# A change to a kernel

A Trainium2 kernel in raw Bass. Each change is traced through the code before it is run; then its result is given, and at the end why.

## The inputs

The reference program's inputs, by name, type and shape:

~~~text
dense_ctx: float32 [512, 16]
ids: int32 [512, 32]
tbl_0: float32 [1250, 32]
tbl_1: float32 [125000, 32]
tbl_2: float32 [125000, 32]
tbl_3: float32 [125000, 32]
tbl_4: float32 [12500, 32]
tbl_5: float32 [12500, 32]
tbl_6: float32 [1250, 32]
tbl_7: float32 [1250, 32]
tbl_8: float32 [125000, 32]
tbl_9: float32 [12500, 32]
tbl_10: float32 [12500, 32]
tbl_11: float32 [125000, 32]
tbl_12: float32 [12500, 32]
tbl_13: float32 [1000, 32]
tbl_14: float32 [125000, 32]
tbl_15: float32 [1000, 32]
tbl_16: float32 [12500, 32]
tbl_17: float32 [125000, 32]
tbl_18: float32 [1000, 32]
tbl_19: float32 [12500, 32]
tbl_20: float32 [1000, 32]
tbl_21: float32 [1000, 32]
tbl_22: float32 [1000, 32]
tbl_23: float32 [1000, 32]
tbl_24: float32 [1250, 32]
tbl_25: float32 [1000, 32]
tbl_26: float32 [1250, 32]
tbl_27: float32 [1000, 32]
tbl_28: float32 [1000, 32]
tbl_29: float32 [1000, 32]
tbl_30: float32 [1250, 32]
tbl_31: float32 [1250, 32]
W_top1: float32 [272, 512]
b_top1: float32 [512]
W_top2: float32 [512, 256]
b_top2: float32 [256]
W_top3: float32 [256, 1]
L0_rec_filter_0: float32 [1, 1024, 128]
L0_rec_filter_1: float32 [1, 4096, 128]
~~~

## The kernel

This version passes the check below.

~~~python
from contextlib import ExitStack
import numpy as np
import concourse.bass as bass
from concourse import mybir
F32 = mybir.dt.float32
F32R = mybir.dt.float32r
I32 = mybir.dt.int32
U32 = mybir.dt.uint32
ALU = mybir.AluOpType
ACT = mybir.ActivationFunctionType
AX = mybir.AxisListType
B, F, D, N, DENSE = 512, 32, 32, 128, 16
TOP1, TOP2 = 512, 256
P = 128
BT = P // D
GB = 16
DT = P // GB
TILES = B // BT
TG = 4
GROUPS = TILES // TG
COLS = TG * P
KP = 5
SH = P // F
BANK = 512
HB = BANK // N
NK = F // HB
RING = 6
SLOTS = 3
BUFS = 3
LASTK = KP - 1
WHOLE = 2
SPLIT = KP - WHOLE
WARM_UP = 22
W1_LOADS = 4
ACT_BANKS = ((0, 1, 3, 5, 6),) * TG
DVE_BANKS = tuple(tuple(k for k in range(NK) if k not in a) for a in ACT_BANKS)
FOLD = F // 4
HALVES = 2
def signals(banks, g, u, k):
    if k < 0:
        g, u, k = (g, u - 1, k + NK) if u else (g.plus(-1), TG - 1, k + NK)
    return g.times(sum(map(len, banks)), sum(map(len, banks[:u])) + sum(x <= k for x in banks[u]))
class Group:
    def __init__(self, i, r):
        self.i, self.r = (i if 0 <= r < SLOTS else i + r // SLOTS), r % SLOTS
    def plus(self, n):
        return Group(self.i, self.r + n)
    def times(self, k, add=0):
        return self.i * (SLOTS * k) + (self.r * k + add)
    def uses(self, k):
        return self.i * k + k
def wait(engine, semaphore, value):
    if not isinstance(value, int) or value > 0:
        engine.wait_ge(semaphore, value)
def over_groups(engine, body):
    body(Group(0, 0), 0)
    body(Group(0, 1), 1)
    loops = (GROUPS - 2) // SLOTS - 1
    with engine.Fori(0, loops) as i:
        for r in range(2, 2 + SLOTS):
            body(Group(i, r), None)
    for g in range(2 + SLOTS * loops, GROUPS):
        body(Group(g // SLOTS, g % SLOTS), g)
LAST = Group((GROUPS - 1) // SLOTS, (GROUPS - 1) % SLOTS)
def tower(nc, ids, bounds, copy_of, ones_of_b, table, dense_t, w0a, w0b, w1, wt1, bt1, wt2, bt2, wt3, y):
    ctx = ExitStack()
    with ctx:
        def sb(name, shape, dt=F32):
            return ctx.enter_context(nc.sbuf_tensor(name, shape, dt))
        def sem(name):
            return ctx.enter_context(nc.semaphore(name))
        et = nc.dram_tensor("et_scratch", [2 * F, B * D], F32, kind="Internal").ap()
        ids_sb = sb("ids_sb", [P, TILES], I32)
        idf = sb("idf", [P, TILES])
        neg = sb("neg", [P, TILES])
        bounds_sb = sb("bounds_sb", [P, 3])
        rows = sb("rows", [P, TILES], U32)
        rows_now = sb("rows_now", [P, SLOTS, TG], U32)
        gat = sb("gat", [P, SLOTS, TG * D])
        es = sb("es", [P, SLOTS, TG, F])
        first = sb("first", [P, COLS])
        second = sb("second", [P, KP, COLS])
        z = sb("z", [P, KP, COLS])
        z_hi = sb("z_hi", [P, KP, COLS], F32R)
        z_lo = sb("z_lo", [P, KP, COLS], F32R)
        copy_sb = sb("copy_sb", [P, 2])
        c = sb("c", [P, COLS])
        c_hi = sb("c_hi", [P, SLOTS, COLS], F32R)
        c_lo = sb("c_lo", [P, SLOTS, COLS], F32R)
        w0_sum = sb("w0_sum", [P, KP, N])
        w0_hi = sb("w0_hi", [P, KP, N], F32R)
        w0_lo = sb("w0_lo", [P, KP, N], F32R)
        w1_hi = sb("w1_hi", [P, F, N], F32R)
        w1_lo = sb("w1_lo", [P, F, N], F32R)
        prod = sb("prod", [P, BUFS, F // 2, N, 2])
        csum = sb("csum", [P, SLOTS, N, TG])
        c1_parts = sb("c1_parts", [P, N, TG])
        c1 = sb("c1", [P, SLOTS, N])
        ones_b = sb("ones_b", [P, GB])
        h0 = sb("h0", [P, B])
        hd = sb("hd", [DENSE, B])
        wt1_sb = sb("wt1_sb", [P, 2, TOP1])
        wt1_d = sb("wt1_d", [DENSE, TOP1])
        bt1_sb = sb("bt1_sb", [P, TOP1 // P])
        wt2_sb = sb("wt2_sb", [P, TOP1 // P, TOP2])
        bt2_sb = sb("bt2_sb", [P, TOP2 // P])
        wt3_sb = sb("wt3_sb", [P, TOP2 // P])
        y_sb = sb("y_sb", [1, B])
        w1_raw, w0_raw = (prod[:, b, :, :, :].rearrange("p a n t -> p (a n t)").rearrange("p (h n) -> p h n", n=N)
                          for b in range(2))
        w0a_sb = w0_raw[:, 0:KP, :]
        w0b_sb = w0_raw[:, KP:2 * KP, :]
        a1 = z[:, 0:4, :]
        a1_hi, a1_lo = (x[:, 0:TOP1 // P * HB, :].rearrange("p (k h) n -> p k (h n)", h=HB) for x in (w1_hi, w1_lo))
        a2 = second[:, 0:2, :]
        wt2_hi, wt2_lo = (x[:, 0:2, :].rearrange("p a (k n) -> p (a k) n", n=TOP2) for x in (z_hi, z_lo))
        wt1_hi, wt1_lo = z_hi[:, 2, :], z_lo[:, 2, :]
        h1_hi, h1_lo = z_hi[:, 3, :], z_lo[:, 3, :]
        ps_y = ctx.enter_context(nc.psum_tensor("ps_y", [P, RING, BANK], F32))
        ps_c = ctx.enter_context(nc.psum_tensor("ps_c", [P, COLS], F32))
        ps_h1 = ctx.enter_context(nc.psum_tensor("ps_h1", [P, B], F32))
        ids_in = sem("ids_in")
        w0_in = sem("w0_in")
        w1_in = [sem(f"w1_in{n}") for n in range(W1_LOADS)]
        top_in = sem("top_in")
        rows_step = sem("rows_step")
        w_ready = sem("w_ready")
        w1_hi_ready = sem("w1_hi_ready")
        w0_step = sem("w0_step")
        ones_in = sem("ones_in")
        rows_staged = sem("rows_staged")
        pool_passed = sem("pool_passed")
        sp_passed = sem("sp_passed")
        gathered = [sem(f"gathered{s}") for s in range(SLOTS)]
        et_written = sem("et_written")
        pairs_in = [sem(f"pairs_in{k}") for k in range(KP)]
        es_ready = sem("es_ready")
        z_ready = sem("z_ready")
        z_hi_ready = sem("z_hi_ready")
        z_lo_ready = sem("z_lo_ready")
        l0_done = sem("l0_done")
        c_ready = sem("c_ready")
        c_hi_ready = sem("c_hi_ready")
        c_lo_ready = sem("c_lo_ready")
        first_c_hi = sem("first_c_hi")
        first_c = sem("first_c")
        first_c_lo = sem("first_c_lo")
        h0_done = sem("h0_done")
        y_ready = sem("y_ready")
        act_scaled = sem("act_scaled")
        dve_scaled = sem("dve_scaled")
        folded = sem("folded")
        reduced = sem("reduced")
        parts_rectified = sem("parts_rectified")
        c1_ready = sem("c1_ready")
        h1_done = sem("h1_done")
        h1_hi_ready = sem("h1_hi_ready")
        h1_lo_ready = sem("h1_lo_ready")
        top_hi_ready = sem("top_hi_ready")
        top_lo_ready = sem("top_lo_ready")
        a1_hi_ready = sem("a1_hi_ready")
        a1_ready = sem("a1_ready")
        a1_lo_ready = sem("a1_lo_ready")
        mm_top = sem("mm_top")
        act_top = sem("act_top")
        y_out = sem("y_out")
        block = ctx.enter_context(nc.Block())
        def buffer_of(g, u):
            return (TG * g.r + u) % BUFS
        def before(g, u, n=1):
            return (g, u - n) if u >= n else (g.plus(-1), u + TG - n)
        def bank_of(g, u, k):
            return (NK * (TG * g.r + u) + k) % RING
        free = [ps_y[:, bank_of(LAST, TG - 1, k), :] for k in range(NK - RING, NK)]
        ps_a1, ps_a2 = free[:TOP1 // P], free[TOP1 // P:]
        @block.sync
        def _(sp):
            sp.dma_start(ids_sb[:, :], ids).then_inc(ids_in, 16)
            sp.dma_start(bounds_sb[:, :], bounds).then_inc(ids_in, 16)
            sp.dma_start(w0a_sb, w0a).then_inc(w0_in, 16)
            sp.dma_start(w0b_sb, w0b).then_inc(w0_in, 16)
            sp.dma_start(copy_sb[:, :], copy_of).then_inc(w0_in, 16)
            sp.dma_start(ones_b[:, :], ones_of_b).then_inc(ones_in, 16)
            for n in range(W1_LOADS):
                fields = slice(n * F // W1_LOADS, (n + 1) * F // W1_LOADS)
                sp.dma_start(w1_raw[:, fields, :], w1[:, fields, :]).then_inc(w1_in[n], 16)
            def pairs(g):
                cols = g.times(COLS)
                sp.wait_ge(gathered[g.r], g.uses(16 * TG))
                sp.sem_inc(sp_passed, 1)
                for copy in range(2):
                    here = et[copy * F:(copy + 1) * F, bass.ds(cols, COLS)].rearrange("f (b c) -> b f c", b=BT)
                    sp.dma_start(here, gat[:, g.r, :]).then_inc(et_written, 16)
                sp.wait_ge(et_written, g.times(32, 32))
                sp.sem_inc(sp_passed, 1)
                wait(sp, z_ready, g.times(KP))
                sp.sem_inc(sp_passed, 1)
                row = B * D
                lead = et[0:1, bass.ds(cols, COLS)]
                def shifted(rows_on, step):
                    return bass.AP(tensor=lead.tensor, offset=lead.offset + rows_on * row,
                                   ap=[[row, F], [step, SH], [1, COLS]])
                sp.dma_start(first[:, :], shifted(0, 0)).then_inc(pairs_in[0], 16)
                for k in range(KP):
                    sp.dma_start(second[:, k, :], shifted(SH * k, row if k < LASTK else 0)).then_inc(pairs_in[k], 16)
            pairs(Group(0, 0))
            for g in range(1, SLOTS):
                pairs(Group(0, g))
            sp.dma_start(wt1_sb[:, :, :], wt1[0:2 * P, :].rearrange("(k p) n -> p k n", p=P)).then_inc(top_in, 16)
            sp.dma_start(wt1_d[:, :], wt1[2 * P:2 * P + DENSE, :]).then_inc(top_in, 16)
            sp.dma_start(wt2_sb[:, :, :], wt2.rearrange("(k p) n -> p k n", p=P)).then_inc(top_in, 16)
            sp.dma_start(wt3_sb[:, :], wt3).then_inc(top_in, 16)
            sp.dma_start(bt1_sb[:, :], bt1).then_inc(top_in, 16)
            sp.dma_start(bt2_sb[:, :], bt2).then_inc(top_in, 16)
            sp.dma_start(hd[:, :], dense_t).then_inc(top_in, 16)
            def body(g, number):
                if number is None or number + SLOTS < GROUPS:
                    pairs(g.plus(SLOTS))
            over_groups(sp, body)
            sp.wait_ge(act_top, 3)
            sp.dma_start(y, y_sb[:, :]).then_inc(y_out, 16)
            sp.wait_ge(y_out, 16)
        @block.gpsimd
        def _(pool):
            def gather(g, tiles):
                if 0 in tiles:
                    stage(g)
                for u in tiles:
                    pool.indirect_dma_start(
                        out=gat[:, g.r, u * D:(u + 1) * D], out_offset=None, in_=table,
                        in_offset=bass.IndirectOffsetOnAxis(ap=rows_now[:, g.r, u:u + 1], axis=0),
                    ).then_inc(gathered[g.r], 16)
            def stage(g):
                if not isinstance(g.i, int) or g.i > 0:
                    pool.wait_ge(es_ready, g.times(1, 1 - SLOTS))
                    pool.wait_ge(et_written, g.times(32, 32 * (1 - SLOTS)))
                nc.gpsimd.tensor_copy(rows_now[:, g.r, :], rows[:, bass.ds(g.times(TG), TG)]).then_inc(rows_staged, 1)
                pool.wait_ge(rows_staged, g.times(1, 1))
                pool.sem_inc(pool_passed, 1)
            def split_z(g, k):
                pool.wait_ge(z_hi_ready, g.times(SPLIT, k + 1 - WHOLE))
                wait(pool, l0_done, g.times(1))
                nc.gpsimd.tensor_tensor(z_lo[:, k, :], z[:, k, :], z_hi[:, k, :].bitcast(F32),
                                        ALU.subtract).then_inc(z_lo_ready, 1)
            def multiply(g, k):
                pool.wait_ge(pairs_in[k], g.times(32, 32) if k == 0 else g.times(16, 16))
                if k < WHOLE:
                    wait(pool, l0_done, g.times(1))
                else:
                    wait(pool, z_lo_ready, g.times(SPLIT, k + 1 - KP))
                nc.gpsimd.tensor_tensor(z[:, k, :], first[:, :], second[:, k, :], ALU.mult).then_inc(z_ready, 1)
            def fold(g, u):
                last_bank = 2 * FOLD // HB - 1
                pool.wait_ge(act_scaled, signals(ACT_BANKS, g, u, last_bank))
                pool.wait_ge(dve_scaled, signals(DVE_BANKS, g, u, last_bank))
                buf = buffer_of(g, u)
                low, high = prod[:, buf, 0:FOLD // 2, :, :], prod[:, buf, FOLD // 2:FOLD, :, :]
                nc.gpsimd.tensor_tensor(high, high, low, ALU.add).then_inc(folded, 1)
            pool.wait_ge(rows_step, 5)
            for g in range(SLOTS):
                gather(Group(0, g), range(TG))
            Z_AT_FIRST = {0: ((1, 0), (1, 1), (1, 2)), 1: ((1, 3), (1, 4)), 3: ((2, 0),)}
            Z_LO_AT_FIRST = {1: (2,), 2: (3, 4)}
            Z_AT = {0: ((1, 1), (1, 2), (1, 3)), 1: ((1, 4),), 3: ((2, 0),)}
            Z_LO_AT = {1: (2, 3), 2: (4,)}
            def body(g, number):
                more = number is None or number + 1 < GROUPS
                for u in range(TG):
                    products = (Z_AT_FIRST if number == 0 else Z_AT).get(u, ())
                    splits = (Z_LO_AT_FIRST if number == 0 else Z_LO_AT).get(u, ()) if more else ()
                    for n in range(max(len(products), len(splits))):
                        if n < len(products) and (number is None or number + products[n][0] < GROUPS):
                            multiply(g.plus(products[n][0]), products[n][1])
                        if n < len(splits):
                            split_z(g.plus(1), splits[n])
                    if u >= 2 and (number is None or number + SLOTS < GROUPS):
                        gather(g.plus(SLOTS), ((0, 1), (2, 3))[u - 2])
                    fold(g, u)
                    if number == GROUPS - 1 and u >= 2:
                        low, whole, high = ((wt2_lo, wt2_sb[:, :, :], wt2_hi), (wt1_lo, wt1_sb[:, 1, :], wt1_hi))[u - 2]
                        pool.wait_ge(top_hi_ready, u - 1)
                        nc.gpsimd.tensor_tensor(low, whole, high.bitcast(F32), ALU.subtract).then_inc(top_lo_ready, 1)
            over_groups(pool, body)
        @block.scalar
        def _(act):
            def split_z(g, k):
                act.wait_ge(z_ready, g.times(KP, k + 1))
                wait(act, l0_done, g.times(1))
                nc.scalar.activation(z_hi[:, k, :], z[:, k, :], ACT.Copy,
                                     scale=copy_sb[:, 0:1] if k == LASTK else 1.0).then_inc(z_hi_ready, 1)
            def rectify(g, tiles=slice(0, TG), hi_ready=c_hi_ready, ready=c_ready):
                act.wait_ge(l0_done, g.times(1, 1))
                cols = slice(tiles.start * P, tiles.stop * P)
                nc.scalar.activation(c_hi[:, g.r, cols], ps_c[:, cols], ACT.Relu).then_inc(hi_ready, 1)
                wait(act, h0_done, g.times(1))
                nc.scalar.activation(c[:, cols], ps_c[:, cols], ACT.Relu).then_inc(ready, 1)
            def rectify_hi(g):
                act.wait_ge(l0_done, g.times(1, 1))
                nc.scalar.activation(c_hi[:, g.r, :], ps_c[:, :], ACT.Relu).then_inc(c_hi_ready, 1)
            def rectify_whole(g):
                act.wait_ge(c_lo_ready, g.times(1, 1))
                act.wait_ge(h0_done, g.times(1))
                nc.scalar.activation(c[:, :], ps_c[:, :], ACT.Relu).then_inc(c_ready, 1)
            def rectify_parts(g):
                act.wait_ge(reduced, g.times(TG * HALVES, TG * HALVES))
                wait(act, c1_ready, g.times(1))
                nc.scalar.activation(c1_parts[:, :, :], csum[:, g.r, :, :], ACT.Relu).then_inc(parts_rectified, 1)
            def scale(g, u, k):
                if k == ACT_BANKS[u][0]:
                    if u == 0:
                        act.wait_ge(es_ready, g.times(1, 1))
                    wait(act, reduced, g.times(TG * HALVES, (u + 1 - BUFS) * HALVES))
                act.wait_ge(y_ready, g.times(TG * NK, u * NK + k + 1))
                for j in range(HB):
                    h = HB * k + j
                    last = nc.scalar.activation(prod[:, buffer_of(g, u), h // 2, :, h % 2],
                                                ps_y[:, bank_of(g, u, k), j * N:(j + 1) * N], ACT.Copy,
                                                scale=es[:, g.r, u, h:h + 1])
                last.then_inc(act_scaled, 1)
            for k in range(NK):
                act.wait_ge(w1_in[k * W1_LOADS // NK], 16)
                nc.scalar.activation(w1_hi[:, k * HB:(k + 1) * HB, :], w1_raw[:, k * HB:(k + 1) * HB, :],
                                     ACT.Copy).then_inc(w1_hi_ready, 1)
            for k in range(WHOLE, KP):
                if k == LASTK:
                    act.wait_ge(w0_in, 48)
                split_z(Group(0, 0), k)
            rectify(Group(0, 0), slice(0, 1), first_c_hi, first_c)
            rectify(Group(0, 0), slice(1, TG))
            act.wait_ge(w_ready, 3)
            def body(g, number):
                more = number is None or number + 1 < GROUPS
                for u in range(TG):
                    for k in range(NK):
                        if k in ACT_BANKS[u]:
                            scale(g, u, k)
                        for (n, chunk), at in (Z_HI_AT_FIRST if number == 0 else Z_HI_AT).items():
                            if at == (u, k) and (number is None or number + n < GROUPS):
                                split_z(g.plus(n), chunk)
                        if (u, k) == (1, 6) and number != 0:
                            rectify_parts(g.plus(-1))
                        if more and (u, k) == (3, 1):
                            rectify_hi(g.plus(1))
                        if more and (u, k) == (3, 6):
                            rectify_whole(g.plus(1))
            Z_HI_AT_FIRST = {(1, 2): (0, 7), (1, 3): (1, 1), (1, 4): (1, 5)}
            Z_HI_AT = {(1, 2): (0, 4), (1, 3): (0, 6), (1, 4): (1, 5)}
            over_groups(act, body)
            rectify_parts(LAST)
            for groups in (range(GROUPS - 1), range(GROUPS - 1, GROUPS)):
                act.wait_ge(h1_done, groups.stop)
                cols = slice(GB * groups.start, GB * groups.stop)
                nc.scalar.activation(h1_hi[:, cols], ps_h1[:, cols], ACT.Copy).then_inc(h1_hi_ready, 1)
            act.wait_ge(top_in, 7 * 16)
            for j in range(TOP1 // P):
                act.wait_ge(mm_top, j + 1)
                nc.scalar.activation(a1_hi[:, j, :], ps_a1[j], ACT.Relu, bias=bt1_sb[:, j:j + 1]).then_inc(a1_hi_ready, 1)
                nc.scalar.activation(a1[:, j, :], ps_a1[j], ACT.Relu, bias=bt1_sb[:, j:j + 1]).then_inc(a1_ready, 1)
            for j in range(TOP2 // P):
                act.wait_ge(mm_top, 5 + j)
                nc.scalar.activation(a2[:, j, :], ps_a2[j], ACT.Relu, bias=bt2_sb[:, j:j + 1]).then_inc(act_top, 1)
            act.wait_ge(mm_top, 7)
            nc.scalar.activation(y_sb[:, :], ps_c[0:1, :], ACT.Copy).then_inc(act_top, 1)
        @block.vector
        def _(dve):
            dve.wait_ge(ids_in, 32)
            nc.vector.tensor_copy(idf[:, :], ids_sb[:, :]).then_inc(rows_step, 1)
            dve.wait_ge(rows_step, 1)
            nc.vector.tensor_scalar(neg[:, :], idf[:, :], 0.0, bounds_sb[:, 1:2], ALU.is_lt, ALU.mult).then_inc(rows_step, 1)
            dve.wait_ge(rows_step, 2)
            nc.vector.tensor_tensor(idf[:, :], idf[:, :], neg[:, :], ALU.add).then_inc(rows_step, 1)
            dve.wait_ge(rows_step, 3)
            nc.vector.tensor_scalar(neg[:, :], idf[:, :], 0.0, bounds_sb[:, 0:1], ALU.max, ALU.min).then_inc(rows_step, 1)
            dve.wait_ge(rows_step, 4)
            nc.vector.tensor_scalar(rows[:, :], neg[:, :], bounds_sb[:, 2:3], None, ALU.add).then_inc(rows_step, 1)
            dve.wait_ge(w0_in, 48)
            nc.vector.tensor_tensor(w0_sum[:, :, :], w0a_sb, w0b_sb, ALU.add).then_inc(w0_step, 1)
            dve.wait_ge(w0_step, 1)
            nc.vector.tensor_copy(w0_hi[:, :, :], w0_sum[:, :, :]).then_inc(w0_step, 1)
            dve.wait_ge(w0_step, 2)
            nc.vector.tensor_tensor(w0_lo[:, 0:LASTK, :], w0_sum[:, 0:LASTK, :], w0_hi[:, 0:LASTK, :].bitcast(F32),
                                    ALU.subtract).then_inc(w_ready, 1)
            nc.vector.scalar_tensor_tensor(out=w0_lo[:, LASTK, :], in0=w0_hi[:, LASTK, :].bitcast(F32), scalar=copy_sb[:, 1:2],
                                           in1=w0_sum[:, LASTK, :], op0=ALU.mult, op1=ALU.add).then_inc(w_ready, 1)
            def turn(g):
                dve.wait_ge(gathered[g.r], g.uses(16 * TG))
                nc.vector.transpose(es[:, g.r, :, :], gat[:, g.r, :].rearrange("p (u o d) -> p o u d", u=TG, d=DT)).then_inc(es_ready, 1)
            def multiply(g, k):
                dve.wait_ge(pairs_in[k], g.times(32, 32) if k == 0 else g.times(16, 16))
                nc.vector.tensor_tensor(z[:, k, :], first[:, :], second[:, k, :], ALU.mult).then_inc(z_ready, 1)
            def split_c(g, tiles=slice(0, TG), ready=c_ready, lo_ready=c_lo_ready):
                dve.wait_ge(ready, g.times(1, 1))
                cols = slice(tiles.start * P, tiles.stop * P)
                nc.vector.tensor_tensor(c_lo[:, g.r, cols], c[:, cols], c_hi[:, g.r, cols].bitcast(F32),
                                        ALU.subtract).then_inc(lo_ready, 1)
            def rest_c(g):
                dve.wait_ge(c_hi_ready, g.times(1, 1))
                nc.vector.scalar_tensor_tensor(out=c_lo[:, g.r, :], in0=ps_c[:, :], scalar=0.0, in1=c_hi[:, g.r, :].bitcast(F32),
                                               op0=ALU.max, op1=ALU.subtract).then_inc(c_lo_ready, 1)
            def sum_h0(g):
                dve.wait_ge(c_ready, g.times(1, 1))
                nc.vector.tensor_reduce(
                    h0[:, bass.ds(g.times(GB), GB)], c[:, :].rearrange("p (o b d) -> p b o d", b=GB, d=DT),
                    AX.XY, ALU.add).then_inc(h0_done, 1)
            def scale(g, u, k):
                if k == DVE_BANKS[u][0]:
                    if u == 0:
                        dve.wait_ge(es_ready, g.times(1, 1))
                    wait(dve, reduced, g.times(TG * HALVES, (u + 1 - BUFS) * HALVES))
                dve.wait_ge(y_ready, g.times(TG * NK, u * NK + k + 1))
                fields = slice(HB * k, HB * (k + 1))
                pairs = slice(HB // 2 * k, HB // 2 * (k + 1))
                nc.vector.tensor_tensor(
                    prod[:, buffer_of(g, u), pairs, :, :],
                    ps_y[:, bank_of(g, u, k), :].rearrange("p (a n t) -> p a n t", n=N, t=2),
                    es[:, g.r, u, fields].rearrange("p (a t) -> p a t", t=2).unsqueeze(2).to_broadcast([P, HB // 2, N, 2]),
                    ALU.mult).then_inc(dve_scaled, 1)
            def reduce(g, u, half):
                if half == 0:
                    dve.wait_ge(folded, g.times(TG, u + 1))
                    dve.wait_ge(act_scaled, signals(ACT_BANKS, g, u, NK - 1))
                    dve.wait_ge(dve_scaled, signals(DVE_BANKS, g, u, NK - 1))
                maps = slice(half * N // HALVES, (half + 1) * N // HALVES)
                nc.vector.tensor_reduce(csum[:, g.r, maps, u], prod[:, buffer_of(g, u), FOLD // 2:F // 2, maps, :].rearrange("p a n t -> p n a t"),
                                        AX.XY, ALU.add).then_inc(reduced, 1)
            def add_parts(g):
                dve.wait_ge(parts_rectified, g.times(1, 1))
                nc.vector.tensor_reduce(c1[:, g.r, :], c1_parts[:, :, :], AX.X, ALU.add).then_inc(c1_ready, 1)
            for k in range(NK):
                dve.wait_ge(w1_hi_ready, k + 1)
                part = slice(k * HB, (k + 1) * HB)
                last = nc.vector.tensor_tensor(w1_lo[:, part, :], w1_raw[:, part, :],
                                               w1_hi[:, part, :].bitcast(F32), ALU.subtract)
            last.then_inc(w_ready, 1)
            turn(Group(0, 0))
            for k in range(KP):
                multiply(Group(0, 0), k)
            for k in range(WHOLE, KP):
                dve.wait_ge(z_hi_ready, k + 1 - WHOLE)
                nc.vector.tensor_tensor(z_lo[:, k, :], z[:, k, :], z_hi[:, k, :].bitcast(F32),
                                        ALU.subtract).then_inc(z_lo_ready, 1)
            split_c(Group(0, 0), slice(0, 1), first_c, first_c_lo)
            split_c(Group(0, 0), slice(1, TG))
            sum_h0(Group(0, 0))
            dve.wait_ge(z_lo_ready, SPLIT)
            dve.wait_ge(w_ready, 3)
            def round_top(out, whole):
                dve.wait_ge(top_in, 7 * 16)
                dve.wait_ge(l0_done, GROUPS)
                nc.vector.tensor_copy(out, whole).then_inc(top_hi_ready, 1)
            def body(g, number):
                more = number is None or number + 1 < GROUPS
                for u in range(TG):
                    for k in range(NK):
                        if k in DVE_BANKS[u]:
                            scale(g, u, k)
                        if k == 2 and not (number == 0 and u < 2):
                            reduce(*before(g, u, 2), 1)
                        if (u, k) == (2, 4) and number != 0:
                            add_parts(g.plus(-1))
                        if k == 6 and not (number == 0 and u == 0):
                            reduce(*before(g, u), 0)
                        if number != 0 and (u, k) == (0, 4):
                            sum_h0(g)
                        if number == GROUPS - 1 and (u, k) == (1, 3):
                            round_top(wt2_hi, wt2_sb[:, :, :])
                        if number == GROUPS - 1 and (u, k) == (2, 3):
                            round_top(wt1_hi, wt1_sb[:, 1, :])
                        if more and (u, k) == (2, 3):
                            turn(g.plus(1))
                        if more and (u, k) == (3, 3):
                            rest_c(g.plus(1))
            over_groups(dve, body)
            reduce(LAST, TG - 2, 1)
            for half in range(HALVES):
                reduce(LAST, TG - 1, half)
            add_parts(LAST)
            dve.wait_ge(h1_hi_ready, 2)
            nc.vector.tensor_tensor(h1_lo, ps_h1[:, :], h1_hi.bitcast(F32), ALU.subtract).then_inc(h1_lo_ready, 1)
            for j in range(TOP1 // P):
                dve.wait_ge(a1_ready, j + 1)
                nc.vector.tensor_tensor(a1_lo[:, j, :], a1[:, j, :], a1_hi[:, j, :].bitcast(F32),
                                        ALU.subtract).then_inc(a1_lo_ready, 1)
        @block.tensor
        def _(pe):
            def layer0(g, k):
                if k == 0:
                    wait(pe, c_ready, g.times(1))
                if k < WHOLE:
                    pe.wait_ge(z_ready, g.times(KP, k + 1))
                    nc.tensor.matmul(ps_c[:, :], w0_sum[:, k, :], z[:, k, :].rearrange("p (b o d) -> p o b d", b=GB, d=DT),
                                     start=(k == 0), stop=False)
                    return
                pe.wait_ge(z_lo_ready, g.times(SPLIT, k + 1 - WHOLE))
                high, low = (x[:, k, :].rearrange("p (b o d) -> p o b d", b=GB, d=DT) for x in (z_hi, z_lo))
                if k == LASTK:
                    nc.tensor.matmul(ps_c[:, :], w0_lo[:, k, :], low, start=False, stop=True).then_inc(l0_done, 1)
                    return
                nc.tensor.matmul(ps_c[:, :], w0_hi[:, k, :], high, start=(k == 0), stop=False)
                nc.tensor.matmul(ps_c[:, :], w0_lo[:, k, :], high, start=False, stop=False)
                nc.tensor.matmul(ps_c[:, :], w0_hi[:, k, :], low, start=False, stop=False)
            def layer1(g, u, k, number):
                if number is None or number > 0 or NK * u + k >= RING:
                    wait(pe, act_scaled, signals(ACT_BANKS, g, u, k - RING))
                    wait(pe, dve_scaled, signals(DVE_BANKS, g, u, k - RING))
                out = ps_y[:, bank_of(g, u, k), :]
                hi, lo = (x[:, g.r, u * P:(u + 1) * P] for x in (c_hi, c_lo))
                w_hi, w_lo = (x[:, k * HB:(k + 1) * HB, :].rearrange("p h n -> p (h n)") for x in (w1_hi, w1_lo))
                nc.tensor.matmul(out, hi, w_hi, start=True, stop=False)
                nc.tensor.matmul(out, hi, w_lo, start=False, stop=False)
                if number == 0 and u == 0 and k == 0:
                    pe.wait_ge(first_c_lo, 1)
                elif k == 0 and u == (1 if number == 0 else 0):
                    pe.wait_ge(c_lo_ready, g.times(1, 1))
                nc.tensor.matmul(out, lo, w_hi, start=False, stop=True).then_inc(y_ready, 1)
            def sum_h1(g):
                pe.wait_ge(c1_ready, g.times(1, 1))
                nc.tensor.matmul(ps_h1[:, bass.ds(g.times(GB), GB)], c1[:, g.r, :], ones_b[:, :],
                                 start=True, stop=True).then_inc(h1_done, 1)
            pe.wait_ge(ones_in, 16)
            pe.wait_ge(w_ready, 2)
            pe.wait_ge(es_ready, 1)
            for n in range(WARM_UP):
                nc.tensor.matmul(ps_y[:, 0, :], w0_hi[:, 0, :], w0_hi[:, 0:BANK // N, :].rearrange("p k n -> p (k n)"),
                                 start=True, stop=True)
            for k in range(KP):
                layer0(Group(0, 0), k)
            pe.wait_ge(w_ready, 3)
            Z_USED_AT_FIRST = ((1, 1), (1, 4), (2, 2), (2, 5), (2, 7))
            Z_USED_AT = ((0, 6), (1, 2), (1, 6), (2, 2), (2, 6))
            def body(g, number):
                more = number is None or number + 1 < GROUPS
                z_used_at = Z_USED_AT_FIRST if number == 0 else Z_USED_AT
                for u in range(TG):
                    if number == 0 and u == 0:
                        pe.wait_ge(first_c_hi, 1)
                    elif u == (1 if number == 0 else 0):
                        pe.wait_ge(c_hi_ready, g.times(1, 1))
                    for k in range(NK):
                        layer1(g, u, k, number)
                        if more and (u, k) in z_used_at:
                            layer0(g.plus(1), z_used_at.index((u, k)))
                        if (u, k) == (3, 3) and number != 0:
                            sum_h1(g.plus(-1))
            over_groups(pe, body)
            pe.wait_ge(top_in, 7 * 16)
            pe.wait_ge(h0_done, GROUPS)
            for j in range(TOP1 // P):
                pe.wait_ge(act_scaled, signals(ACT_BANKS, LAST, TG - 1, NK - RING + j))
                pe.wait_ge(dve_scaled, signals(DVE_BANKS, LAST, TG - 1, NK - RING + j))
                cols = slice(j * P, (j + 1) * P)
                nc.tensor.matmul(ps_a1[j], wt1_sb[:, 0, cols], h0[:, :], start=True, stop=False)
                nc.tensor.matmul(ps_a1[j], wt1_d[:, cols], hd[:, :], start=False, stop=False)
            pe.wait_ge(h1_hi_ready, 1)
            sum_h1(LAST)
            pe.wait_ge(top_lo_ready, 2)
            pe.wait_ge(h1_hi_ready, 2)
            for j in range(TOP1 // P):
                nc.tensor.matmul(ps_a1[j], wt1_hi[:, j * P:(j + 1) * P], h1_hi, start=False, stop=False)
                nc.tensor.matmul(ps_a1[j], wt1_lo[:, j * P:(j + 1) * P], h1_hi, start=False, stop=False)
            pe.wait_ge(h1_lo_ready, 1)
            for j in range(TOP1 // P):
                nc.tensor.matmul(ps_a1[j], wt1_hi[:, j * P:(j + 1) * P], h1_lo, start=False, stop=True).then_inc(mm_top, 1)
            for k in range(TOP1 // P):
                pe.wait_ge(a1_hi_ready, k + 1)
                for j in range(TOP2 // P):
                    cols = slice(j * P, (j + 1) * P)
                    nc.tensor.matmul(ps_a2[j], wt2_hi[:, k, cols], a1_hi[:, k, :], start=(k == 0), stop=False)
                    nc.tensor.matmul(ps_a2[j], wt2_lo[:, k, cols], a1_hi[:, k, :], start=False, stop=False)
                pe.wait_ge(a1_lo_ready, k + 1)
                for j in range(TOP2 // P):
                    last = nc.tensor.matmul(ps_a2[j], wt2_hi[:, k, j * P:(j + 1) * P], a1_lo[:, k, :],
                                            start=False, stop=(k == TOP1 // P - 1))
                    if k == TOP1 // P - 1:
                        last.then_inc(mm_top, 1)
            for k in range(TOP2 // P):
                pe.wait_ge(act_top, k + 1)
                last = nc.tensor.matmul(ps_c[0:1, :], wt3_sb[:, k:k + 1], a2[:, k, :],
                                        start=(k == 0), stop=(k == TOP2 // P - 1))
            last.then_inc(mm_top, 1)
def filters_by_bank(w1):
    w = w1.reshape(NK, HB, N, N).transpose(2, 0, 1, 3)
    out = np.empty((N, NK, HB * N), w1.dtype)
    for k in range(NK):
        bank = w[:, k]
        if k in DVE_BANKS[0]:
            bank = bank.reshape(N, HB // 2, 2, N).transpose(0, 1, 3, 2)
        out[:, k] = bank.reshape(N, HB * N)
    return out.reshape(N, F, N)
def pair_rows():
    a = np.full((F, SH, KP), F * F)
    b = np.full((F, SH, KP), F * F)
    for k in range(KP):
        for s in range(SH):
            dist = SH * k + (s if k < LASTK else 0)
            if k == LASTK and s == SH - 1:
                continue
            for h in range(F):
                m = (h + dist) % F
                if dist < F // 2 or (dist == F // 2 and h < F // 2):
                    a[h, s, k] = F * h + m
                    if dist:
                        b[h, s, k] = F * m + h
    return a.reshape(P, KP), b.reshape(P, KP)
def kernel(**inputs):
    import concourse.bacc as bacc
    from concourse.bass_utils import run_bass_kernel_spmd
    x = {name: np.asarray(a) for name, a in inputs.items()}
    tables = [x[f"tbl_{f}"] for f in range(F)]
    counts = np.array([t.shape[0] for t in tables])
    bases = np.cumsum(counts) - counts
    rows_a, rows_b = pair_rows()
    w0 = np.concatenate([x["L0_rec_filter_0"][0], np.zeros((1, N), np.float32)])
    arrays = {
        "ids": np.ascontiguousarray(x["ids"].reshape(GROUPS, BT, TG, F).transpose(1, 3, 0, 2).reshape(P, TILES)),
        "bounds": np.tile(np.stack([counts - 1, counts, bases], 1).astype(np.float32), (BT, 1)),
        "copy_of": np.tile(np.array([[0, 0], [1, 0], [0, -1], [0, 0]], np.float32), (F, 1)),
        "ones_of_b": np.kron(np.eye(GB, dtype=np.float32), np.ones((DT, 1), np.float32)),
        "table": np.concatenate(tables),
        "dense_t": np.ascontiguousarray(x["dense_ctx"].T),
        "w0a": w0[rows_a],
        "w0b": w0[rows_b],
        "w1": filters_by_bank(x["L0_rec_filter_1"][0]),
        "wt1": x["W_top1"],
        "bt1": np.ascontiguousarray(x["b_top1"].reshape(TOP1 // P, P).T),
        "wt2": x["W_top2"],
        "bt2": np.ascontiguousarray(x["b_top2"].reshape(TOP2 // P, P).T),
        "wt3": np.ascontiguousarray(x["W_top3"].reshape(TOP2 // P, P).T),
    }
    nc = bacc.Bacc("TRN2", target_bir_lowering=False, num_devices=1)
    args = [nc.dram_tensor(n, a.shape, mybir.dt.from_np(a.dtype), kind="ExternalInput").ap() for n, a in arrays.items()]
    y = nc.dram_tensor("y", (1, B), F32, kind="ExternalOutput").ap()
    tower(nc, *args, y)
    r = run_bass_kernel_spmd(nc, [arrays], core_ids=[0])
    return r.results[0]["y"].reshape(B, 1)
~~~

## The check

Each version is built for the chip and then run in the instruction-level simulator with its race detector on. The run must end, and the outputs must be finite and agree with the reference within bounds. A version can fail by a data race, a semaphore race, a deadlock, NaN or inf, wrong values, a read of memory that it has not written, or a refusal by the build. The simulator fills memory that was never written with NaN and refuses most reads of bytes that still belong to an earlier tile.

## Change 1, to the kernel above

~~~diff
--- before.py
+++ after.py
@@ -30,7 +30,10 @@
 LASTK = KP - 1
 WHOLE = 2
 SPLIT = KP - WHOLE
-WARM_UP = 22
+WARM_UP = 8
+FIRST_ROWS = SLOTS * TG
+PICKS = {"first": 0, 0: 1, 1: 2, 2: 3, 3: 4, 4: 5}
+PICK_ORDER = (4, 0, 1, 2, 3)
 W1_LOADS = 4
 ACT_BANKS = ((0, 1, 3, 5, 6),) * TG
 DVE_BANKS = tuple(tuple(k for k in range(NK) if k not in a) for a in ACT_BANKS)
@@ -62,7 +65,7 @@
     for g in range(2 + SLOTS * loops, GROUPS):
         body(Group(g // SLOTS, g % SLOTS), g)
 LAST = Group((GROUPS - 1) // SLOTS, (GROUPS - 1) % SLOTS)
-def tower(nc, ids, bounds, copy_of, ones_of_b, table, dense_t, w0a, w0b, w1, wt1, bt1, wt2, bt2, wt3, y):
+def tower(nc, ids, bounds, copy_of, ones_of_b, picks, table, dense_t, w0a, w0b, w1, wt1, bt1, wt2, bt2, wt3, y):
     ctx = ExitStack()
     with ctx:
         def sb(name, shape, dt=F32):
@@ -84,6 +87,7 @@
         z_hi = sb("z_hi", [P, KP, COLS], F32R)
         z_lo = sb("z_lo", [P, KP, COLS], F32R)
         copy_sb = sb("copy_sb", [P, 2])
+        picks_sb = sb("picks_sb", [P, BT, 2, P + P // 2])
         c = sb("c", [P, COLS])
         c_hi = sb("c_hi", [P, SLOTS, COLS], F32R)
         c_lo = sb("c_lo", [P, SLOTS, COLS], F32R)
@@ -107,7 +111,7 @@
         wt3_sb = sb("wt3_sb", [P, TOP2 // P])
         y_sb = sb("y_sb", [1, B])
         w1_raw, w0_raw = (prod[:, b, :, :, :].rearrange("p a n t -> p (a n t)").rearrange("p (h n) -> p h n", n=N)
-                          for b in range(2))
+                          for b in (2, 1))
         w0a_sb = w0_raw[:, 0:KP, :]
         w0b_sb = w0_raw[:, KP:2 * KP, :]
         a1 = z[:, 0:4, :]
@@ -126,6 +130,11 @@
         rows_step = sem("rows_step")
         w_ready = sem("w_ready")
         w1_hi_ready = sem("w1_hi_ready")
+        w1_lo_ready = sem("w1_lo_ready")
+        picks_zeroed = sem("picks_zeroed")
+        picks_in = sem("picks_in")
+        picked = sem("picked")
+        first_copied = sem("first_copied")
         w0_step = sem("w0_step")
         ones_in = sem("ones_in")
         rows_staged = sem("rows_staged")
@@ -180,6 +189,9 @@
             sp.dma_start(w0a_sb, w0a).then_inc(w0_in, 16)
             sp.dma_start(w0b_sb, w0b).then_inc(w0_in, 16)
             sp.dma_start(copy_sb[:, :], copy_of).then_inc(w0_in, 16)
+            sp.wait_ge(picks_zeroed, 1)
+            for q in range(BT):
+                sp.dma_start(picks_sb[q * F:(q + 1) * F, q, :, :], picks).then_inc(picks_in, 16)
             sp.dma_start(ones_b[:, :], ones_of_b).then_inc(ones_in, 16)
             for n in range(W1_LOADS):
                 fields = slice(n * F // W1_LOADS, (n + 1) * F // W1_LOADS)
@@ -191,7 +203,7 @@
                 for copy in range(2):
                     here = et[copy * F:(copy + 1) * F, bass.ds(cols, COLS)].rearrange("f (b c) -> b f c", b=BT)
                     sp.dma_start(here, gat[:, g.r, :]).then_inc(et_written, 16)
-                sp.wait_ge(et_written, g.times(32, 32))
+                sp.wait_ge(et_written, g.times(32))
                 sp.sem_inc(sp_passed, 1)
                 wait(sp, z_ready, g.times(KP))
                 sp.sem_inc(sp_passed, 1)
@@ -203,7 +215,6 @@
                 sp.dma_start(first[:, :], shifted(0, 0)).then_inc(pairs_in[0], 16)
                 for k in range(KP):
                     sp.dma_start(second[:, k, :], shifted(SH * k, row if k < LASTK else 0)).then_inc(pairs_in[k], 16)
-            pairs(Group(0, 0))
             for g in range(1, SLOTS):
                 pairs(Group(0, g))
             sp.dma_start(wt1_sb[:, :, :], wt1[0:2 * P, :].rearrange("(k p) n -> p k n", p=P)).then_inc(top_in, 16)
@@ -233,9 +244,9 @@
             def stage(g):
                 if not isinstance(g.i, int) or g.i > 0:
                     pool.wait_ge(es_ready, g.times(1, 1 - SLOTS))
-                    pool.wait_ge(et_written, g.times(32, 32 * (1 - SLOTS)))
+                    wait(pool, et_written, g.times(32, -32 * SLOTS))
                 nc.gpsimd.tensor_copy(rows_now[:, g.r, :], rows[:, bass.ds(g.times(TG), TG)]).then_inc(rows_staged, 1)
-                pool.wait_ge(rows_staged, g.times(1, 1))
+                pool.wait_ge(rows_staged, g.times(1, 1 - SLOTS))
                 pool.sem_inc(pool_passed, 1)
             def split_z(g, k):
                 pool.wait_ge(z_hi_ready, g.times(SPLIT, k + 1 - WHOLE))
@@ -243,7 +254,7 @@
                 nc.gpsimd.tensor_tensor(z_lo[:, k, :], z[:, k, :], z_hi[:, k, :].bitcast(F32),
                                         ALU.subtract).then_inc(z_lo_ready, 1)
             def multiply(g, k):
-                pool.wait_ge(pairs_in[k], g.times(32, 32) if k == 0 else g.times(16, 16))
+                pool.wait_ge(pairs_in[k], g.times(32 if k == 0 else 16))
                 if k < WHOLE:
                     wait(pool, l0_done, g.times(1))
                 else:
@@ -256,9 +267,14 @@
                 buf = buffer_of(g, u)
                 low, high = prod[:, buf, 0:FOLD // 2, :, :], prod[:, buf, FOLD // 2:FOLD, :, :]
                 nc.gpsimd.tensor_tensor(high, high, low, ALU.add).then_inc(folded, 1)
+            nc.gpsimd.memset(picks_sb[:, :, :, :], 0.0).then_inc(picks_zeroed, 1)
             pool.wait_ge(rows_step, 5)
-            for g in range(SLOTS):
-                gather(Group(0, g), range(TG))
+            for n in range(FIRST_ROWS):
+                pool.indirect_dma_start(
+                    out=gat[:, n // TG, n % TG * D:(n % TG + 1) * D], out_offset=None, in_=table,
+                    in_offset=bass.IndirectOffsetOnAxis(ap=rows[:, n:n + 1], axis=0),
+                ).then_inc(gathered[n // TG], 16)
+            pool.wait_ge(rows_step, 10)
             Z_AT_FIRST = {0: ((1, 0), (1, 1), (1, 2)), 1: ((1, 3), (1, 4)), 3: ((2, 0),)}
             Z_LO_AT_FIRST = {1: (2,), 2: (3, 4)}
             Z_AT = {0: ((1, 1), (1, 2), (1, 3)), 1: ((1, 4),), 3: ((2, 0),)}
@@ -317,21 +333,27 @@
                                                 ps_y[:, bank_of(g, u, k), j * N:(j + 1) * N], ACT.Copy,
                                                 scale=es[:, g.r, u, h:h + 1])
                 last.then_inc(act_scaled, 1)
-            for k in range(NK):
-                act.wait_ge(w1_in[k * W1_LOADS // NK], 16)
-                nc.scalar.activation(w1_hi[:, k * HB:(k + 1) * HB, :], w1_raw[:, k * HB:(k + 1) * HB, :],
-                                     ACT.Copy).then_inc(w1_hi_ready, 1)
-            for k in range(WHOLE, KP):
-                if k == LASTK:
-                    act.wait_ge(w0_in, 48)
-                split_z(Group(0, 0), k)
+            def round_w1(banks):
+                for k in banks:
+                    act.wait_ge(w1_in[k * W1_LOADS // NK], 16)
+                    nc.scalar.activation(w1_hi[:, k * HB:(k + 1) * HB, :], w1_raw[:, k * HB:(k + 1) * HB, :],
+                                         ACT.Copy).then_inc(w1_hi_ready, 1)
+            round_w1((0, 1))
+            act.wait_ge(picked, 1)
+            nc.scalar.activation(first[:, :], ps_y[:, PICKS["first"], :], ACT.Copy).then_inc(first_copied, 1)
+            round_w1((2, 3))
+            act.wait_ge(w0_in, 48)
+            act.wait_ge(z_ready, 1)
+            nc.scalar.activation(z_hi[:, LASTK, :], z[:, LASTK, :], ACT.Copy, scale=copy_sb[:, 0:1]).then_inc(z_hi_ready, SPLIT)
+            round_w1((4, 5, 6, 7))
             rectify(Group(0, 0), slice(0, 1), first_c_hi, first_c)
             rectify(Group(0, 0), slice(1, TG))
-            act.wait_ge(w_ready, 3)
             def body(g, number):
                 more = number is None or number + 1 < GROUPS
                 for u in range(TG):
                     for k in range(NK):
+                        if number == 0 and (u, k) == (2, 0):
+                            act.wait_ge(w1_lo_ready, NK)
                         if k in ACT_BANKS[u]:
                             scale(g, u, k)
                         for (n, chunk), at in (Z_HI_AT_FIRST if number == 0 else Z_HI_AT).items():
@@ -364,15 +386,18 @@
         @block.vector
         def _(dve):
             dve.wait_ge(ids_in, 32)
-            nc.vector.tensor_copy(idf[:, :], ids_sb[:, :]).then_inc(rows_step, 1)
-            dve.wait_ge(rows_step, 1)
-            nc.vector.tensor_scalar(neg[:, :], idf[:, :], 0.0, bounds_sb[:, 1:2], ALU.is_lt, ALU.mult).then_inc(rows_step, 1)
-            dve.wait_ge(rows_step, 2)
-            nc.vector.tensor_tensor(idf[:, :], idf[:, :], neg[:, :], ALU.add).then_inc(rows_step, 1)
-            dve.wait_ge(rows_step, 3)
-            nc.vector.tensor_scalar(neg[:, :], idf[:, :], 0.0, bounds_sb[:, 0:1], ALU.max, ALU.min).then_inc(rows_step, 1)
-            dve.wait_ge(rows_step, 4)
-            nc.vector.tensor_scalar(rows[:, :], neg[:, :], bounds_sb[:, 2:3], None, ALU.add).then_inc(rows_step, 1)
+            for part, at in ((slice(0, FIRST_ROWS), 0), (slice(FIRST_ROWS, TILES), 5)):
+                nc.vector.tensor_copy(idf[:, part], ids_sb[:, part]).then_inc(rows_step, 1)
+                dve.wait_ge(rows_step, at + 1)
+                nc.vector.tensor_scalar(neg[:, part], idf[:, part], 0.0, bounds_sb[:, 1:2], ALU.is_lt,
+                                        ALU.mult).then_inc(rows_step, 1)
+                dve.wait_ge(rows_step, at + 2)
+                nc.vector.tensor_tensor(idf[:, part], idf[:, part], neg[:, part], ALU.add).then_inc(rows_step, 1)
+                dve.wait_ge(rows_step, at + 3)
+                nc.vector.tensor_scalar(neg[:, part], idf[:, part], 0.0, bounds_sb[:, 0:1], ALU.max,
+                                        ALU.min).then_inc(rows_step, 1)
+                dve.wait_ge(rows_step, at + 4)
+                nc.vector.tensor_scalar(rows[:, part], neg[:, part], bounds_sb[:, 2:3], None, ALU.add).then_inc(rows_step, 1)
             dve.wait_ge(w0_in, 48)
             nc.vector.tensor_tensor(w0_sum[:, :, :], w0a_sb, w0b_sb, ALU.add).then_inc(w0_step, 1)
             dve.wait_ge(w0_step, 1)
@@ -385,9 +410,9 @@
             def turn(g):
                 dve.wait_ge(gathered[g.r], g.uses(16 * TG))
                 nc.vector.transpose(es[:, g.r, :, :], gat[:, g.r, :].rearrange("p (u o d) -> p o u d", u=TG, d=DT)).then_inc(es_ready, 1)
-            def multiply(g, k):
-                dve.wait_ge(pairs_in[k], g.times(32, 32) if k == 0 else g.times(16, 16))
-                nc.vector.tensor_tensor(z[:, k, :], first[:, :], second[:, k, :], ALU.mult).then_inc(z_ready, 1)
+            def multiply_picked(k, place):
+                dve.wait_ge(picked, place)
+                nc.vector.tensor_tensor(z[:, k, :], first[:, :], ps_y[:, PICKS[k], :], ALU.mult).then_inc(z_ready, 1)
             def split_c(g, tiles=slice(0, TG), ready=c_ready, lo_ready=c_lo_ready):
                 dve.wait_ge(ready, g.times(1, 1))
                 cols = slice(tiles.start * P, tiles.stop * P)
@@ -426,24 +451,24 @@
             def add_parts(g):
                 dve.wait_ge(parts_rectified, g.times(1, 1))
                 nc.vector.tensor_reduce(c1[:, g.r, :], c1_parts[:, :, :], AX.X, ALU.add).then_inc(c1_ready, 1)
-            for k in range(NK):
+            def rest_w1(k):
                 dve.wait_ge(w1_hi_ready, k + 1)
                 part = slice(k * HB, (k + 1) * HB)
-                last = nc.vector.tensor_tensor(w1_lo[:, part, :], w1_raw[:, part, :],
-                                               w1_hi[:, part, :].bitcast(F32), ALU.subtract)
-            last.then_inc(w_ready, 1)
+                nc.vector.tensor_tensor(w1_lo[:, part, :], w1_raw[:, part, :],
+                                        w1_hi[:, part, :].bitcast(F32), ALU.subtract).then_inc(w1_lo_ready, 1)
+            rest_w1(0)
+            rest_w1(1)
+            dve.wait_ge(first_copied, 1)
+            for place, k in enumerate(PICK_ORDER):
+                multiply_picked(k, place + 2)
+            dve.wait_ge(z_hi_ready, SPLIT)
+            nc.vector.tensor_tensor(z_lo[:, LASTK, :], z[:, LASTK, :], z_hi[:, LASTK, :].bitcast(F32),
+                                    ALU.subtract).then_inc(z_lo_ready, SPLIT)
             turn(Group(0, 0))
-            for k in range(KP):
-                multiply(Group(0, 0), k)
-            for k in range(WHOLE, KP):
-                dve.wait_ge(z_hi_ready, k + 1 - WHOLE)
-                nc.vector.tensor_tensor(z_lo[:, k, :], z[:, k, :], z_hi[:, k, :].bitcast(F32),
-                                        ALU.subtract).then_inc(z_lo_ready, 1)
+            rest_w1(2)
+            rest_w1(3)
             split_c(Group(0, 0), slice(0, 1), first_c, first_c_lo)
-            split_c(Group(0, 0), slice(1, TG))
-            sum_h0(Group(0, 0))
-            dve.wait_ge(z_lo_ready, SPLIT)
-            dve.wait_ge(w_ready, 3)
+            rest_w1(4)
             def round_top(out, whole):
                 dve.wait_ge(top_in, 7 * 16)
                 dve.wait_ge(l0_done, GROUPS)
@@ -452,8 +477,14 @@
                 more = number is None or number + 1 < GROUPS
                 for u in range(TG):
                     for k in range(NK):
+                        if number == 0 and u == 0 and k in (0, 3, 5):
+                            rest_w1({0: 5, 3: 6, 5: 7}[k])
+                        if number == 0 and (u, k) == (0, 6):
+                            split_c(g, slice(1, TG))
                         if k in DVE_BANKS[u]:
                             scale(g, u, k)
+                        if number == 0 and (u, k) == (1, 2):
+                            sum_h0(g)
                         if k == 2 and not (number == 0 and u < 2):
                             reduce(*before(g, u, 2), 1)
                         if (u, k) == (2, 4) and number != 0:
@@ -483,11 +514,14 @@
                                         ALU.subtract).then_inc(a1_lo_ready, 1)
         @block.tensor
         def _(pe):
-            def layer0(g, k):
+            def layer0(g, k, number=None):
                 if k == 0:
                     wait(pe, c_ready, g.times(1))
-                if k < WHOLE:
-                    pe.wait_ge(z_ready, g.times(KP, k + 1))
+                if k < WHOLE or (number == 0 and k < LASTK):
+                    if number == 0:
+                        pe.wait_ge(z_ready, PICK_ORDER.index(k) + 1)
+                    else:
+                        pe.wait_ge(z_ready, g.times(KP, k + 1))
                     nc.tensor.matmul(ps_c[:, :], w0_sum[:, k, :], z[:, k, :].rearrange("p (b o d) -> p o b d", b=GB, d=DT),
                                      start=(k == 0), stop=False)
                     return
@@ -503,6 +537,8 @@
                 if number is None or number > 0 or NK * u + k >= RING:
                     wait(pe, act_scaled, signals(ACT_BANKS, g, u, k - RING))
                     wait(pe, dve_scaled, signals(DVE_BANKS, g, u, k - RING))
+                if number == 0 and u == 0:
+                    pe.wait_ge(w1_lo_ready, k + 1)
                 out = ps_y[:, bank_of(g, u, k), :]
                 hi, lo = (x[:, g.r, u * P:(u + 1) * P] for x in (c_hi, c_lo))
                 w_hi, w_lo = (x[:, k * HB:(k + 1) * HB, :].rearrange("p h n -> p (h n)") for x in (w1_hi, w1_lo))
@@ -519,13 +555,19 @@
                                  start=True, stop=True).then_inc(h1_done, 1)
             pe.wait_ge(ones_in, 16)
             pe.wait_ge(w_ready, 2)
-            pe.wait_ge(es_ready, 1)
             for n in range(WARM_UP):
                 nc.tensor.matmul(ps_y[:, 0, :], w0_hi[:, 0, :], w0_hi[:, 0:BANK // N, :].rearrange("p k n -> p (k n)"),
                                  start=True, stop=True)
+            pe.wait_ge(picks_in, 16 * BT)
+            pe.wait_ge(gathered[0], 16 * TG)
+            for load in ("first",) + PICK_ORDER:
+                table_of, shift = {"first": (1, 0), LASTK: (1, P // 2)}.get(load) or (0, 16 * load)
+                for q in range(BT):
+                    last = nc.tensor.matmul(ps_y[:, PICKS[load], q * P:(q + 1) * P], picks_sb[:, q, table_of, shift:shift + P],
+                                            gat[:, 0, :], start=True, stop=True)
+                last.then_inc(picked, 1)
             for k in range(KP):
-                layer0(Group(0, 0), k)
-            pe.wait_ge(w_ready, 3)
+                layer0(Group(0, 0), k, 0)
             Z_USED_AT_FIRST = ((1, 1), (1, 4), (2, 2), (2, 5), (2, 7))
             Z_USED_AT = ((0, 6), (1, 2), (1, 6), (2, 2), (2, 6))
             def body(g, number):
@@ -587,6 +629,12 @@
             bank = bank.reshape(N, HB // 2, 2, N).transpose(0, 1, 3, 2)
         out[:, k] = bank.reshape(N, HB * N)
     return out.reshape(N, F, N)
+def row_picks():
+    step, same = (np.zeros((F, P + P // 2), np.float32) for _ in range(2))
+    for p in range(P + P // 2):
+        step[(p // SH + p % SH) % F, p] = 1
+        same[p // SH % F, p] = 1
+    return np.stack([step, same], 1)
 def pair_rows():
     a = np.full((F, SH, KP), F * F)
     b = np.full((F, SH, KP), F * F)
@@ -616,6 +664,7 @@
         "bounds": np.tile(np.stack([counts - 1, counts, bases], 1).astype(np.float32), (BT, 1)),
         "copy_of": np.tile(np.array([[0, 0], [1, 0], [0, -1], [0, 0]], np.float32), (F, 1)),
         "ones_of_b": np.kron(np.eye(GB, dtype=np.float32), np.ones((DT, 1), np.float32)),
+        "picks": row_picks(),
         "table": np.concatenate(tables),
         "dense_t": np.ascontiguousarray(x["dense_ctx"].T),
         "w0a": w0[rows_a],
~~~

### Trace

1. The diff in order.
   - Constants: `WARM_UP` 22 to 8; new `FIRST_ROWS` = 12, `PICKS` (bank per load), `PICK_ORDER` = (4,0,1,2,3).
   - Buffers: new `picks_sb`; `w1_raw` moves to `prod` buffer 2, `w0_raw` stays in buffer 1; five semaphores are added.
   - SP: loads picks; `et_written` threshold drops by 32; `pairs(Group(0, 0))` is gone.
   - Pool: thresholds in `stage` and `multiply` are shifted; memset; the first 12 gathers read `rows` directly.
   - ACT: W1 rounding is interleaved with the copy of `first` and one `z_hi`; the `w_ready` 3 wait becomes `w1_lo_ready` at (2,0).
   - DVE: row computation in two parts; group 0 products read `ps_y`; W1 remainders and `split_c`/`sum_h0` are spread out.
   - PE: pick matmuls; group 0 `layer0` uses fp32 for k=2,3; `layer1` waits on `w1_lo_ready`.
   - Host: `row_picks`, and "picks" placed between "ones_of_b" and "table", matching the new signature.

2. Shapes and values of the picks. Each DMA fills partitions q*32..q*32+31 of `picks_sb[:, q]` with [32,2,192]; the memset zeroes the rest first, and SP waits `picks_zeroed` 1. A matmul gives out[m,c] = gat[32q + field(m), c] in columns q*128+c. The scratch layout `"f (b c) -> b f c"` has the same column. For k=3, shift is 48, so m+48 has quotient f+12 and remainder s: field (f+12+s) mod 32, as `shifted(SH * 3, row)` gave. For k=4, table 1 with shift 64 gives f+16, as step 0 with `rows_on` 16 gave. The last column used is 192, the width. Values agree.

3. Does PSUM hold the picks safely? "first" takes bank 0 and k takes bank k+1, so 0..5 of `RING` 6. Four `start=True` matmuls share a bank in disjoint columns. The Trainium skill (PSUM) says `first_mm` clears bits and not data, and nothing accumulates afterwards. ACT reads bank 0 after `picked` 1 while PE has moved to bank 5; DVE reads bank 5 after `picked` 2, then bank 1 after 3, up to bank 4 after 6. `layer1` rewrites banks 0..5 only after `layer0` k=3 waited `z_ready` 5, behind all five DVE reads, and DVE waited `first_copied` before them. No bank has two engines at once.

4. Group 0 counts. `z_ready` 1 is k=4, so ACT's `z_ready` 1 is the right product. ACT adds 3 to `z_hi_ready`; DVE waits 3, then adds 3 to `z_lo_ready`. PE waits z_ready 2,3,4,5 for k=0..3 and z_lo 3+0 for k=4. `w0_sum` and `w0_lo` are covered by `w_ready` 2, now its total; all three waits for 3 are removed. One question: is `then_inc(z_hi_ready, SPLIT)` a legal compute increment? The Trainium skill's key constraints speak of compute semaphores incrementing by 1. The printed call takes an amount, and no printed check refuses 3; this remains a build risk and not a demonstrated fault.

5. Could group 1 overwrite z while PE reads group 0? z[2] and z[3] are now read by PE itself, and `multiply(1,2)` waits only z_lo_ready 1, which DVE's 3 may satisfy early. But Pool issues `multiply(1,0)` first, and that waits `l0_done` 1, placed on the last `layer0` matmul; the TensorE page states matmuls complete in program order. Closed by that wait.

6. Shifted scratch counts. g=1: SP writes two DMAs and waits 32; g=2: 64; g=31: 992. It then waits `z_ready` 5g; for g=1 that is 5, after DVE's last read of `first`, so the DMA over ACT's copy is ordered. Pool's `pairs_in` for g=1 wants 32 (k=0) or 16; exactly those DMAs have been issued. Stage(3): 96-96 = 0, skipped by `wait`; stage(5): 64, the writes of groups 1 and 2; stage(31): 896 = 28 groups. `rows_staged` at g=3 wants 1, the first increment.

7. Slot 0 of `gat` has no scratch write for group 0, and PE now reads it. Gather(3) overwrites it at body 0, u=2. Its stage waits `es_ready` 1 for the transpose; Pool's earlier `l0_done` 1 wait covers PE's picks, which precede `layer0` on PE. Ordered.

8. Rows in two parts. Pool waits rows_step 5 (columns 0..11), gathers n=0..11 into slots n//4, each semaphore reaching 64. DVE continues in columns 12..127 with waits 6..9; Pool waits 10 before any `stage`. Byte ranges are disjoint.

9. Aliases in `prod`. Buffer 0 is free for u=0. Buffer 1 (u=1): `w0_raw` was read by DVE before `w_ready`, which PE awaited before any `y_ready`. Buffer 2 (u=2): ACT waits `w1_lo_ready` 8 at (2,0). For DVE, its `scale` (2,2) follows its own `rest_w1(7)`; at (0,7) it waited y_ready 8, for which PE waited w1_lo 8, so its own reads are known complete. ACT's reads are covered by `w1_hi_ready`.

10. Deadlock walk. DVE reaches `rest_w1(1)` with ACT's banks 0,1; PE picks need `w_ready` 2, picks and `gathered[0]`, none dependent on W1. ACT copies `first`, rounds 2,3, waits z_ready 1, writes z_hi, rounds 4..7, then rectifies after `l0_done`. DVE does turn, remainders 2,3, `split_c` of tile 0, remainder 4. In body 0: k=0 remainder 5; scale(2) needs y_ready 3, hence w1_lo 3; remainder 6; scale(4) needs w1_lo 5; remainder 7; `split_c` at k=6 needs `c_ready` 1, which ACT posts before its body. scale(7) needs w1_lo 8 and ring banks 0,1 freed by ACT. PE's u=1 then finds c_lo_ready 1. No cycle.

11. `c` after the move: `sum_h0` at (1,2) reads group 0's c; ACT's next write in `rectify_whole(1)` waits `h0_done` 1. PE overwrites `ps_c` for group 1 only after `c_ready` 1, behind both rectify reads. Apart from the shifted counts of step 6, the mid-loop groups and the tail run as before.

12. Operands: the pick is fp32 by fp32 into one bank; DVE has one PSUM input; the memset on GpSimd is in SBUF. The space sum is 178,340 + 6,144 = 184,484 bytes, about 28 KiB below 208 KiB.

13. The riskiest new access is PE's read of z[2], z[3] and `gat` slot 0, closed by Pool's `wait(pool, l0_done, g.times(1))` in `multiply(1,0)`. The increment by 3 is the residual doubt. The forecast is a pass.

Verdict before the run: it passes the check (chance of passing: 83 in 100).

### Result

The version passed the check. It also gave the right result on a Trainium2 chip.

## Why change 1 passed

A near version failed with a data race:

~~~text
PsumBankConflict: PSUM bank conflict (core 0): PE WRITE(ps_y) and the earlier PE WRITE(ps_y) both use PSUM bank 0, partitions 0-31, and nothing orders them: the earlier instruction is PE instruction #9 and engine PE is only synchronized with PE instructions through #0. PSUM collision: two Tensor Engine matmuls from different row tiles (stationary operands at SBUF partitions 0 and 32, tiling mode 32x128) write the same PSUM bank quadrant (partitions 0-127 and 0-127) without ordering. The PE array runs different row tiles of one tiling mode concurrently; on trn2 this is NRT error 1004 (PSUM_COLLISION) at 4 or more fp32 columns per matmul and silently wrong sums at 1-2 columns.
[cut]
~~~

From that version to this one (the hunks that bear on the fault; 2 others are left out):

~~~diff
--- before.py
+++ after.py
@@ -88,5 +88,5 @@
         z_lo = sb("z_lo", [P, KP, COLS], F32R)
         copy_sb = sb("copy_sb", [P, 2])
-        picks_sb = sb("picks_sb", [P, 2, P + P // 2])
+        picks_sb = sb("picks_sb", [P, BT, 2, P + P // 2])
         c = sb("c", [P, COLS])
         c_hi = sb("c_hi", [P, SLOTS, COLS], F32R)
@@ -186,8 +187,10 @@
             sp.dma_start(ids_sb[:, :], ids).then_inc(ids_in, 16)
             sp.dma_start(bounds_sb[:, :], bounds).then_inc(ids_in, 16)
-            sp.dma_start(picks_sb[:, :, :], picks).then_inc(picks_in, 16)
             sp.dma_start(w0a_sb, w0a).then_inc(w0_in, 16)
             sp.dma_start(w0b_sb, w0b).then_inc(w0_in, 16)
             sp.dma_start(copy_sb[:, :], copy_of).then_inc(w0_in, 16)
+            sp.wait_ge(picks_zeroed, 1)
+            for q in range(BT):
+                sp.dma_start(picks_sb[q * F:(q + 1) * F, q, :, :], picks).then_inc(picks_in, 16)
             sp.dma_start(ones_b[:, :], ones_of_b).then_inc(ones_in, 16)
             for n in range(W1_LOADS):
@@ -265,4 +268,5 @@
                 low, high = prod[:, buf, 0:FOLD // 2, :, :], prod[:, buf, FOLD // 2:FOLD, :, :]
                 nc.gpsimd.tensor_tensor(high, high, low, ALU.add).then_inc(folded, 1)
+            nc.gpsimd.memset(picks_sb[:, :, :, :], 0.0).then_inc(picks_zeroed, 1)
             pool.wait_ge(rows_step, 5)
             for n in range(FIRST_ROWS):
@@ -555,12 +559,11 @@
                 nc.tensor.matmul(ps_y[:, 0, :], w0_hi[:, 0, :], w0_hi[:, 0:BANK // N, :].rearrange("p k n -> p (k n)"),
                                  start=True, stop=True)
-            pe.wait_ge(picks_in, 16)
+            pe.wait_ge(picks_in, 16 * BT)
             pe.wait_ge(gathered[0], 16 * TG)
             for load in ("first",) + PICK_ORDER:
                 table_of, shift = {"first": (1, 0), LASTK: (1, P // 2)}.get(load) or (0, 16 * load)
                 for q in range(BT):
-                    rows_of = slice(q * F, (q + 1) * F)
-                    last = nc.tensor.matmul(ps_y[:, PICKS[load], q * P:(q + 1) * P], picks_sb[rows_of, table_of, shift:shift + P],
-                                            gat[rows_of, 0, :], start=True, stop=True)
+                    last = nc.tensor.matmul(ps_y[:, PICKS[load], q * P:(q + 1) * P], picks_sb[:, q, table_of, shift:shift + P],
+                                            gat[:, 0, :], start=True, stop=True)
                 last.then_inc(picked, 1)
             for k in range(KP):
~~~

The easiest place to break is the group 0 picks. For each load, four `start=True` matmuls write one `ps_y` bank back to back, in disjoint columns, with no wait between them.

The near version sliced both operands by `rows_of`, so each q used 32 SBUF partitions. The message names stationary operands at partitions 0 and 32, tiling mode 32x128, both writing bank 0. It says different row tiles of one mode run concurrently. The PSUM skill page likewise says that different row tiles may not access one bank at the same time and that software must order them. Disjoint columns do not help.

Here `picks_sb[:, q, table_of, shift:shift + P]` and `gat[:, 0, :]` span all 128 partitions, so every pick is one full-height tile. On the TensorE page matmuls complete in program order. The sum stays limited to block q because `memset(picks_sb[:, :, :, :], 0.0)` zeroes the table, `sp.wait_ge(picks_zeroed, 1)` holds the loads, and only partitions `q * F:(q + 1) * F` of slice q get ones. `picks_in` 64 covers the four loads, and `gathered[0]` 64 fills all of gat slot 0.

Neighbouring uses are ordered: `z_ready` 5 precedes `layer1`'s rewriting of banks 0 to 5.

The trace in hindsight. The forecast was right. Steps 3 to 10 decided it: bank reuse, shifted counts, aliases and the deadlock walk all recount correctly, and step 12's sum of 184,484 bytes is exact. The gap is in step 3. It tested the four matmuls in one bank only for cleared bits, and never asked whether their operands start in different row tiles, the hazard the near version hit. Step 2 noted the zeroed table but not that full height is what keeps the writes in one row tile. The result settles step 4's open doubt: the increment of 3 through `then_inc(z_hi_ready, SPLIT)` builds, and the version was right on the chip.

To carry over. When small-contraction matmuls are added that write one PSUM bank without waits between them, check the start partition and height of their SBUF operands: different row tiles of one tiling mode that write the same bank quadrant collide even in disjoint columns, while zero-padded full-height operands stay in one tile.
